# A change to a kernel

A Trainium2 kernel in Tile. Each change is traced through the code before it is run; then its result is given, and at the end why.

## The inputs

The reference program's inputs, by name, type and shape:

~~~text
x: float32 [32, 96, 56, 56]
L0_conv_w1: float32 [576, 96, 1, 1]
L0_conv_g1: float32 [576]
L0_conv_b1: float32 [576]
L0_conv_m1: float32 [576]
L0_conv_v1: float32 [576]
L0_conv_w2: float32 [576, 1, 3, 3]
L0_conv_g2: float32 [576]
L0_conv_b2: float32 [576]
L0_conv_m2: float32 [576]
L0_conv_v2: float32 [576]
L0_conv_se_w1: float32 [24, 576, 1, 1]
L0_conv_se_b1: float32 [24]
L0_conv_se_w2: float32 [576, 24, 1, 1]
L0_conv_se_b2: float32 [576]
L0_conv_w3: float32 [96, 576, 1, 1]
L0_conv_g3: float32 [96]
L0_conv_b3: float32 [96]
L0_conv_m3: float32 [96]
L0_conv_v3: float32 [96]
L1_conv_ln_g: float32 [2, 96]
L1_conv_ln_b: float32 [2, 96]
L1_conv_in_w: float32 [2, 96, 384]
L1_conv_conv_w: float32 [2, 192, 4]
L1_conv_conv_b: float32 [2, 192]
L1_conv_xproj_w: float32 [2, 192, 38]
L1_conv_dt_w: float32 [2, 6, 192]
L1_conv_dt_b: float32 [2, 192]
L1_conv_A_log: float32 [2, 192, 16]
L1_conv_Dp: float32 [2, 192]
L1_conv_out_w: float32 [2, 192, 96]
L1_conv_gp_w: float32 [96, 96]
L1_conv_gp_b: float32 [96]
L1_conv_fus_w: float32 [96, 192]
L1_conv_fus_b: float32 [96]
L1_conv_bn_g: float32 [96]
L1_conv_bn_b: float32 [96]
~~~

## The kernel

This version passes the check below. Parts that the changes do not touch are left out, as marked.

~~~python
from contextlib import ExitStack
import numpy as np
import concourse.bass as bass
import concourse.tile as tile
from concourse import bass_isa, mybir
from concourse._compat import with_exitstack
from concourse.masks import make_identity
F32 = mybir.dt.float32
AF = mybir.ActivationFunctionType
ALU = mybir.AluOpType
AX = mybir.AxisListType
PSUM = bass.MemoryType.PSUM
DRAM = bass.MemoryType.DRAM
EPS = 1e-5
B, C, H, W = 32, 96, 56, 56
L = H * W
HID, RED = 576, 24
NCT = 5
CTP = [128, 128, 128, 128, 64]
NL, NS, DIN, RANK, KC = 2, 16, 192, 6, 4
LC = 784
HB = LC // 2
NQ = L // LC
RB = HB // W
DG = 8
DB, SN = 32, 4
SG = NS // SN
NB = DIN // 64
NT = 2 * NB * SG
TK = 112
NK = LC // TK
# ... lines 32 to 38 left out
def conv_mamba_kernel(ctx, tc, a, out):
    nc = tc.nc
    v, s, g, pe, sp = nc.vector, nc.scalar, nc.gpsimd, nc.tensor, nc.sync
    const = ctx.enter_context(tc.tile_pool(name="const", bufs=1))
    dram = ctx.enter_context(tc.tile_pool(name="dram", bufs=1, space=DRAM))
    def halves(ap):
        return ap.rearrange("p (a l) -> p a l", a=2)
    x1d = [dram.tile([C, L], F32, name=f"x1d{b}", tag=f"x1d{b}") for b in range(B)]
    pred = [dram.tile([C, L], F32, name=f"pred{b}", tag=f"pred{b}") for b in range(B)]
    def load(name, shape):
        t = const.tile(list(shape), F32, name=name, tag=name)
        sp.dma_start(t, a[name])
        return t
    cp = load("cp", [C, NCP])
    epsc = const.tile([128, 1], F32, name="epsc", tag="epsc")
    v.memset(epsc, EPS)
    gpw = load("gpw", [C, C])
    fusw = load("fusw", [C, 2, C])
    g2 = const.tile([C, B], F32, name="g2", tag="g2")
    stats = const.tile([C, B * NQ * 2, 6], F32, name="stats", tag="stats")
    def bn_fold(pool, gam, bet, mean, var, p, n, name):
        inv = pool.tile([p, n], F32, name=f"inv{name}", tag=f"inv{name}")
        sh = pool.tile([p, n], F32, name=f"sh{name}", tag=f"sh{name}")
        s.activation(inv, var, AF.Sqrt, bias=epsc[:p])
# ... lines 63 to 67 left out
    with ExitStack() as ph:
        wts = ph.enter_context(tc.tile_pool(name="l0w", bufs=1))
        small = ph.enter_context(tc.tile_pool(name="l0s", bufs=2))
        xin = ph.enter_context(tc.tile_pool(name="l0x", bufs=3))
        hp3 = ph.enter_context(tc.tile_pool(name="l0hp", bufs=1))
        hid = ph.enter_context(tc.tile_pool(name="l0h", bufs=6))
        xo = ph.enter_context(tc.tile_pool(name="l0o", bufs=2))
        sps = ph.enter_context(tc.tile_pool(name="l0ps", bufs=2, space=PSUM))
        mm = ph.enter_context(tc.tile_pool(name="mm", bufs=3, space=PSUM))
        def banks(name):
            return mm.tile([128, 2, 512], F32, name=name, tag="mm")
        def loadw(name, shape):
            t = wts.tile(list(shape), F32, name=name, tag=name)
            sp.dma_start(t, a[name])
            return t
        hp = loadw("hp", [128, NCT, NHP])
        w1 = loadw("w1", [C, HID])
        w3 = loadw("w3", [128, NCT, C])
        sew1 = loadw("sew1", [128, NCT, RED])
        sew2 = loadw("sew2", [RED, NCT, 128])
        seb1 = loadw("seb1", [RED, 1])
        def fake_quant(w, p, shape, name):
            mx = small.tile([p, 1], F32, name=f"mx{name}", tag=f"mx{name}", bufs=1)
            sc = small.tile([p, 1], F32, name=f"sc{name}", tag=f"sc{name}", bufs=1)
            rs = small.tile([p, 1], F32, name=f"rs{name}", tag=f"rs{name}", bufs=1)
            q = small.tile([p, *shape], F32, name=f"q{name}", tag=f"q{name}", bufs=1)
            axis = AX.X if len(shape) == 1 else AX.XY
            v.tensor_reduce(mx, w, axis, ALU.max, apply_absolute_value=True)
            g.partition_all_reduce(sc, mx, p, bass_isa.ReduceOp.max)
            v.tensor_scalar(sc, sc, 1.0 / 127.0, None, ALU.mult)
            v.reciprocal(rs, sc)
            v.tensor_scalar(q, w, rs, None, ALU.mult)
            v.tensor_scalar(q, q, ROUND, ROUND, ALU.add, ALU.subtract)
            v.tensor_scalar(q, q, sc, None, ALU.mult)
# ... lines 102 to 106 left out
        inv1, sh1 = bn_fold(wts, hp[:, :, G1], hp[:, :, B1], hp[:, :, M1], hp[:, :, V1], 128, NCT, "1")
        inv2, sh2 = bn_fold(wts, hp[:, :, G2], hp[:, :, B2], hp[:, :, M2], hp[:, :, V2], 128, NCT, "2")
        inv3, sh3 = bn_fold(wts, cp[:, G3 : G3 + 1], cp[:, B3 : B3 + 1], cp[:, M3 : M3 + 1], cp[:, V3 : V3 + 1], C, 1, "3")
        ident = wts.tile([128, 128], F32, name="ident", tag="ident")
        make_identity(nc, ident)
        diag = {}
        for ct in sorted({ct for ct, _ in PE_HALVES}):
            d = wts.tile([128, 9, 128], F32, name=f"diag{ct}", tag=f"diag{ct}")
            for k in range(9):
                v.tensor_scalar(d[:, k, :], ident, hp[:, ct, TAP + k : TAP + k + 1], None, ALU.mult)
# ... lines 117 to 119 left out
        for i in range(NHB):
            t = hp3.tile([128, H + 2, W + 2], F32, name=f"hpad{i}", tag=f"hpad{i}")
            v.memset(t, 0.0)
            hpad.append(t)
        xs, h2s, pools = {}, {}, {}
        def load_x(b):
            xs[b] = xin.tile([C, L], F32, name=f"x{b}", tag="x")
            sp.dma_start(xs[b], a["x"][b])
        def expand(n):
            b, ct = divmod(n, NCT)
            p, hb = CTP[ct], hpad[n % NHB]
            for q in range(NQ):
                ps = banks(f"c1_{n}_{q}")
                for k in range(2):
                    c0 = q * LC + k * HB
                    pe.matmul(ps[:p, k, :HB], w1[:, ct * 128 : ct * 128 + p], xs[b][:, c0 : c0 + HB], start=True, stop=True)
                r0 = 1 + q * 2 * RB
                s.activation(
                    hb[:p, r0 : r0 + 2 * RB, 1 : W + 1].rearrange("p (a r) w -> p a r w", a=2),
                    ps[:p, :, :HB].rearrange("p a (r w) -> p a r w", w=W),
                    AF.Silu, bias=sh1[:p, ct : ct + 1], scale=inv1[:p, ct : ct + 1],
                )
        def depthwise(n):
            b, ct = divmod(n, NCT)
# ... lines 144 to 146 left out
            if ct == 0:
                pools[b] = small.tile([128, NCT, 4], F32, name=f"pool{b}", tag="pool", bufs=3)
            bias, scale = sh2[:p, ct : ct + 1], inv2[:p, ct : ct + 1]
            for half in range(2):
                c0 = half * (L // 2)
                if (ct, half) in PE_HALVES:
                    for q in range(NQ // 2):
                        ps = banks(f"dw_{n}_{half}_{q}")
                        for k in range(2):
                            r0 = half * (H // 2) + (2 * q + k) * RB
                            for t in range(9):
                                dy, dx = divmod(t, 3)
                                pe.matmul(
                                    ps[:p, k, :HB], diag[ct][:p, t, :p],
                                    hb[:p, r0 + dy : r0 + dy + RB, dx : dx + W],
                                    start=t == 0, stop=t == 8,
                                )
                        cq = c0 + q * LC
                        s.activation(halves(h2[:p, cq : cq + LC]), ps[:p, :, :HB], AF.Silu, bias=bias, scale=scale)
                else:
                    r0 = half * (H // 2)
                    acc = h2[:p, c0 : c0 + L // 2]
                    acc3 = acc.rearrange("p (r w) -> p r w", w=W)
                    for t in range(9):
                        dy, dx = divmod(t, 3)
                        src = hb[:p, r0 + dy : r0 + dy + H // 2, dx : dx + W]
                        tap = hp[:p, ct, TAP + t : TAP + t + 1]
                        if t == 0:
                            v.tensor_scalar(acc3, src, tap, None, ALU.mult)
                        else:
                            v.scalar_tensor_tensor(acc3, src, tap, acc3, ALU.mult, ALU.add)
                    s.activation(acc, acc, AF.Silu, bias=bias, scale=scale)
                v.tensor_reduce(pools[b][:p, ct, half : half + 1], h2[:p, c0 : c0 + L // 2], AX.X, ALU.add)
        def project(b):
            pool = pools.pop(b)
            hsum = small.tile([128, NCT], F32, name=f"hsum{b}", tag="hsum")
            for ct in range(NCT):
                p = CTP[ct]
                v.tensor_add(hsum[:p, ct : ct + 1], pool[:p, ct, 0:1], pool[:p, ct, 1:2])
            p1 = sps.tile([128, 512], F32, name=f"se1_{b}", tag="sps")
            for ct in range(NCT):
                p = CTP[ct]
                pe.matmul(p1[:RED, 0:1], sew1[:p, ct, :], hsum[:p, ct : ct + 1], start=ct == 0, stop=ct == NCT - 1)
            s1 = small.tile([RED, 1], F32, name=f"s1_{b}", tag="s1")
            s.activation(s1, p1[:RED, 0:1], AF.Silu, bias=seb1, scale=1.0 / L)
            p2 = sps.tile([128, 512], F32, name=f"se2_{b}", tag="sps")
            for ct in range(NCT):
                pe.matmul(p2[:, ct : ct + 1], sew2[:, ct, :], s1, start=True, stop=True)
            gate = small.tile([128, NCT], F32, name=f"gate{b}", tag="gate")
            v.tensor_add(gate, hp[:, :, SEB2], p2[:, :NCT])
            s.activation(gate, gate, AF.Sigmoid)
            w3s = small.tile([128, NCT, C], F32, name=f"w3s{b}", tag="w3s")
            for ct in range(NCT):
                v.tensor_scalar(w3s[:, ct, :], w3[:, ct, :], gate[:, ct : ct + 1], None, ALU.mult)
            xsum = small.tile([C, NQ], F32, name=f"xsum{b}", tag="xsum")
            for q in range(NQ):
                ps = banks(f"c3_{b}_{q}")
                for k in range(2):
                    c0 = q * LC + k * HB
                    for ct in range(NCT):
                        p = CTP[ct]
                        pe.matmul(
                            ps[:C, k, :HB], w3s[:p, ct, :], h2s[b * NCT + ct][:p, c0 : c0 + HB],
                            start=ct == 0, stop=ct == NCT - 1,
                        )
                x1 = xo.tile([C, LC], F32, name=f"x1_{b}_{q}", tag="x1")
                s.activation(halves(x1), ps[:C, :, :HB], AF.Identity, bias=sh3, scale=inv3)
                g.tensor_add(x1, x1, xs[b][:, q * LC : (q + 1) * LC])
                v.tensor_reduce(xsum[:, q : q + 1], x1, AX.X, ALU.add)
                sp.dma_start(x1d[b][:, q * LC : (q + 1) * LC], x1)
            xm = small.tile([C, 1], F32, name=f"xmean{b}", tag="xmean")
            v.tensor_reduce(xm, xsum, AX.X, ALU.add)
            p3 = sps.tile([128, 512], F32, name=f"gp1_{b}", tag="sps")
            pe.matmul(p3[:C, 0:1], gpw, xm, start=True, stop=True)
            gp = small.tile([C, 1], F32, name=f"gp{b}", tag="gp")
            s.activation(gp, p3[:C, 0:1], AF.Relu, bias=cp[:, GPB : GPB + 1], scale=1.0 / L)
            p4 = sps.tile([128, 512], F32, name=f"gp2_{b}", tag="sps")
            pe.matmul(p4[:C, 0:1], fusw[:, 1, :], gp, start=True, stop=True)
            s.activation(g2[:, b : b + 1], p4[:C, 0:1], AF.Identity, bias=cp[:, FUSB : FUSB + 1])
            xs.pop(b)
            for ct in range(NCT):
                h2s.pop(b * NCT + ct)
        load_x(0)
        load_x(1)
        expand(0)
        for n in range(B * NCT):
            if n + 1 < B * NCT:
                expand(n + 1)
            depthwise(n)
            b, ct = divmod(n, NCT)
            if ct == 0 and b > 0:
                project(b - 1)
            if ct == 0 and b > 0 and b + 1 < B:
                load_x(b + 1)
# ... lines 241 to 253 stand in the diff
            return pp.tile([128, 512], F32, name=name, tag="p")
        def wt(shape, tag, bufs, n):
# ... lines 256 to 266 stand in the diff
        v.tensor_reduce(rel, eye.rearrange("p (m s) -> p m s", s=SN), AX.X, ALU.add)
        def pieces():
            for m in range(DIN // DB):
                hc, c0 = divmod(m * DB, C)
                for h in range(2):
                    r0 = h * 64 + m % 2 * DB
                    yield slice(r0, r0 + DB), m // 2, h, slice(c0, c0 + DB), hc
        outw = wts.tile([128, NL, NB, C], F32, name="outw", tag="outwb")
        dp = wts.tile([128, NL, NB, 2], F32, name="dp", tag="dpb")
# ... lines 276 to 283 stand in the diff
        for j in range(SG):
            for m in range(DB // DG):
                pe.matmul(
                    ps[m * 32 : m * 32 + 32, j * NL * 2 * NB : (j + 1) * NL * 2 * NB], move[:, j].rearrange("p d s -> p (d s)"),
                    araw[:, :, m :: DB // DG], start=True, stop=True,
                )
        s.activation(acol, ps[:, : SG * NL * 2 * NB].rearrange("p (j i t) -> p j i t", j=SG, i=NL), AF.Exp)
# ... lines 291 to 299 stand in the diff
            pe.matmul(ps[: C + 1, : 2 * DIN], lnb[:, i, :], inw[:, i, :], start=True, stop=True)
            v.tensor_copy(inx[C : C + 1, i, :], ps[C : C + 1, :DIN])
            v.tensor_copy(wz[C : C + 1, i, :], ps[C : C + 1, DIN : 2 * DIN])
            gain = cp[:, LNG + i : LNG + i + 1]
            v.tensor_scalar(inx[:C, i, :], inw[:, i, :DIN], gain, None, ALU.mult)
            v.tensor_scalar(wz[:C, i, :], inw[:, i, DIN:], gain, None, ALU.mult)
            for h in range(2):
                cols = slice(h * C, h * C + C)
                ps, pb = bank(f"cw_{i}_{h}"), bank(f"cb_{i}_{h}")
                for o in range(KC + 1):
                    to = ps[: C + 1, o * C : o * C + C] if o < KC else pb[: C + 1, :C]
                    pe.matmul(to, dpc[:, i, h, o : o + 1].to_broadcast([C, C + 1]), eye[:C, :C], start=True, stop=True)
                v.tensor_mul(
                    wx[:, i, :, cols], ps[: C + 1, : KC * C].rearrange("p (o m) -> p o m", o=KC),
                    inx[:, i, cols].unsqueeze(1).to_broadcast([C + 1, KC, C]),
                )
                last_tap = wx[C : C + 1, i, KC - 1, cols]
                v.tensor_add(last_tap, last_tap, pb[C : C + 1, :C])
        wbc = wts.tile([128, NL, NB, 2, 2 * NS], F32, name="wbc", tag="wbc")
        g.memset(wbc, 0.0)
        wd = wts.tile([128, NL, NB, NB, 128], F32, name="wd", tag="wd")
        g.memset(wd, 0.0)
# ... lines 322 to 329 stand in the diff
                pe.matmul(ps[:RANK, i * C : i * C + C], xpw[:, i, h, :RANK], eye[:C, :C], start=True, stop=True)
            v.tensor_copy(xdt[:, :, h * C : h * C + C], ps[:RANK, : NL * C].rearrange("p (i m) -> p i m", i=NL))
            ps = bank(f"outt_{h}")
            pe.matmul(ps[:C, :C], oww[:, NL - 1, h, :], eye[:C, :C], start=True, stop=True)
            v.tensor_copy(outt[:, h * C : h * C + C], ps[:C, :C])
        for i in range(NL):
            for k in range(NB):
                ps = bank(f"wd_{i}_{k}")
                for h in range(2):
                    r = slice(h * 64, h * 64 + 64)
                    pe.matmul(ps[r, :DIN], xdt[:, i, k * 64 : k * 64 + 64], dtw[:, i, :], start=True, stop=True)
                    v.tensor_copy(wd[r, i, k, :, r], ps[r, :DIN].rearrange("p (k m) -> p k m", k=NB))
                v.tensor_scalar(dd[:, i, k, :], eye, dp[:, i, k, 1:2], None, ALU.mult)
        for k in range(NB):
            ps = bank(f"wf_{k}")
            for h in range(2):
                r = slice(h * 64, h * 64 + 64)
                pe.matmul(ps[r, :C], outt[:, k * 64 : k * 64 + 64], fusw[:, 0, :], start=True, stop=True)
            v.tensor_copy(outw[:, NL - 1, k, :], ps[:, :C])
        state = [wts.tile([128, NT], F32, name=f"state{i}", tag=f"state{i}") for i in range(NL)]
        xns = [[wts.tile([C + 1, KC - 1 + LC], F32, name=f"xn{i}{m}", tag=f"xn{i}{m}") for m in range(2)] for i in range(NL)]
# ... lines 351 to 494 stand in the diff
        def fetch(at):
            n, t = divmod(at, NT)
            if n >= len(units):
                return
            k, j, p = place(t)
            d = data[n]
            if j == 0:
                for tag in ("delta", "u"):
                    to = d[tag, k, p] = wt([128, LC], f"{tag}b", 4, f"{n}_{t}")
                    c0 = DB * (2 * k + p)
                    sp.dma_start(to, d[tag][c0 : c0 + DB, :].unsqueeze(1).to_broadcast([DB, SN, LC]))
            if k == 0 and p == 0:
                for m, tag in enumerate("BC"):
                    to = d[tag, j] = wt([128, LC], tag, 5, f"{n}_{t}")
                    c0 = m * NS + j * SN
                    sp.dma_start(to, d["bc"][c0 : c0 + SN, :].unsqueeze(0).to_broadcast([DB, SN, LC]))
        bxs, das, hhs, hcs, yps = {}, {}, {}, {}, {}
        def decay(at):
            n, t = divmod(at, NT)
            i, d = units[n][1], data[n]
            k, j, p = place(t)
            da = das[at] = dpool.tile([128, 1024], F32, name=f"da_{at}", tag="da")
            s.activation(da[:, :LC], d["delta", k, p], AF.Exp, scale=acol[:, j, i, 2 * k + p : 2 * k + p + 1])
            bx = bxs[at] = wt([128, LC], "bx", 3, at)
            v.tensor_mul(bx, d["u", k, p], d["B", j])
        def scan(at):
            n, t = divmod(at, NT)
            (c, i), d = units[n], data[n]
            k, j, p = place(t)
            hh = hhs[at] = wt([128, LC], "hh", 3, at)
            v.tensor_tensor_scan(
                hh, das.pop(at)[:, :LC], bxs.pop(at), state[i][:, t : t + 1] if c % NQ else 0.0, ALU.mult, ALU.add
            )
            hc = hcs[at] = wt([128, LC], "hc", 4, at)
            g.tensor_mul(hc, hh, d["C", j])
        def save(at):
            n, t = divmod(at, NT)
            c, i = units[n]
            hh = hhs.pop(at)
            if c % NQ + 1 < NQ:
                s.copy(state[i][:, t : t + 1], hh[:, LC - 1 : LC])
        def reduce(at):
            n, t = divmod(at, NT)
            i, d = units[n][1], data[n]
            k, j, p = place(t)
            if j == 0 and p == 0:
                yps[k] = ypool.tile([128, 512], F32, name=f"y_{n}_{k}", tag="y")
                pe.matmul(yps[k][:, :HB], dd[:, i, k, :], d["xc"][:, k, :], start=True, stop=False, skip_group_check=True)
            hc = hcs.pop(at)
            for h in range(2):
                r0 = h * 64 + p * DB
                pe.matmul(
# ... lines 547 to 591 stand in the diff
        mv = one.tile([C, 2], F32, name="mv", tag="mv")
        v.bn_aggr(mv, stats.rearrange("p n k -> p (n k)"))
        inv, sh = bn_fold(one, cp[:, BNG : BNG + 1], cp[:, BNB : BNB + 1], mv[:, 0:1], mv[:, 1:2], C, 1, "bn")
        for b in range(B):
            pre = last.tile([C, L], F32, name=f"lp{b}", tag="lp")
            res = last.tile([C, L], F32, name=f"lr{b}", tag="lr")
            sp.dma_start(pre, pred[b])
            sp.dma_start(res, x1d[b])
            s.activation(pre, pre, AF.Identity, bias=sh, scale=inv)
            v.tensor_add(res, res, pre)
            sp.dma_start(out[b], res)
def _layout(inp):
    f = {k: np.asarray(x) for k, x in inp.items()}
    l0 = {k[len("L0_conv_"):]: x for k, x in f.items() if k.startswith("L0_conv_")}
    l1 = {k[len("L1_conv_"):]: x for k, x in f.items() if k.startswith("L1_conv_")}
    def tiles(x):
        x = x.reshape(HID, -1)
        x = np.concatenate([x, np.zeros((NCT * 128 - HID, x.shape[1]), x.dtype)])
        return x.reshape(NCT, 128, -1).transpose(1, 0, 2)
    hidden = ["g1", "b1", "m1", "v1", "g2", "b2", "m2", "v2", "se_b2", "w2"]
    chans = [l0[k] for k in ("g3", "b3", "m3", "v3")] + [l1[k] for k in ("gp_b", "fus_b", "bn_g", "bn_b")]
    din = np.concatenate([l1["conv_w"]] + [l1[k][:, :, None] for k in ("conv_b", "dt_b", "Dp")], axis=2)
    at = np.arange(128)
    sel = np.zeros((C, NT // 2, 128), np.float32)
    for j in range(NT // 2):
        sel[DG * j + at % DG, j, at] = 1.0
    arrays = {
        "x": f["x"].reshape(B, C, L),
        "hp": np.concatenate([tiles(l0[k]) for k in hidden], axis=2),
        "w1": l0["w1"].reshape(HID, C).T,
        "w3": tiles(l0["w3"].reshape(C, HID).T),
        "sew1": tiles(l0["se_w1"].reshape(RED, HID).T),
        "sew2": tiles(l0["se_w2"]).transpose(2, 1, 0),
        "seb1": l0["se_b1"][:, None],
        "cp": np.concatenate([np.stack(chans, axis=1), l1["ln_g"].T, l1["ln_b"].T], axis=1),
        "gpw": l1["gp_w"].T,
        "fusw": l1["fus_w"].reshape(C, 2, C).transpose(2, 1, 0),
        "inw": l1["in_w"].transpose(1, 0, 2),
        "xpw": l1["xproj_w"].reshape(NL, 2, C, -1).transpose(2, 0, 1, 3),
        "dtw": l1["dt_w"].transpose(1, 0, 2),
        "outw": l1["out_w"].reshape(NL, 2, C, C).transpose(2, 0, 1, 3),
        "dp": din.reshape(NL, 2, C, -1).transpose(2, 0, 1, 3),
        "acol": l1["A_log"].reshape(NL, NT, DG, NS).transpose(3, 2, 0, 1).reshape(128, NL, NT),
        "cen": np.eye(C, dtype=np.float32) - np.float32(1.0 / C),
        "mean1": np.full((C, 1), 1.0 / C, np.float32),
        "eyek": np.eye(TK, dtype=np.float32),
        "sel": sel,
        "rel": sel.transpose(2, 1, 0),
    }
    return {k: np.ascontiguousarray(x) for k, x in arrays.items()}
def kernel(**inputs):
    import concourse.bacc as _bacc
    from concourse.bass_utils import run_bass_kernel_spmd as _run
    nc = _bacc.Bacc("TRN2", target_bir_lowering=False, num_devices=1)
    arrays, aps = {}, {}
    for name, x in _layout(inputs).items():
        arrays[f"in_{name}_dram"] = x
        aps[name] = nc.dram_tensor(f"in_{name}_dram", x.shape, mybir.dt.from_np(x.dtype), kind="ExternalInput").ap()
    out = nc.dram_tensor("out_0_dram", (B, C, L), F32, kind="ExternalOutput").ap()
    with tile.TileContext(nc) as tc:
        conv_mamba_kernel(tc, aps, out)
    r = _run(nc, [arrays], core_ids=[0])
    return r.results[0]["out_0_dram"].reshape(B, C, H, W)
~~~

## The check

Each version is built for the chip and then run in the instruction-level simulator with its race detector on. The run must end, and the outputs must be finite and agree with the reference within bounds. A version can fail by a data race, a semaphore race, a deadlock, NaN or inf, wrong values, a read of memory that it has not written, or a refusal by the build. The simulator fills memory that was never written with NaN and refuses most reads of bytes that still belong to an earlier tile. Tile gives a tile its slot at its first write; tiles of one tag take their slots in the order in which the code first writes them, while other ready work may be reordered; a deadlock over slots is found when the kernel is built. The race detector takes semaphore waits and drains, with what follows from them, as order. Queue order serves between TensorE's matmuls and transposes, except in the row-tile case below; on another engine it does not order a compute instruction's write after an earlier compute instruction's read, whatever the distance. It also counts as data races, when nothing orders them, two engines on one PSUM bank and 32-partition quadrant, reads included; two matmuls from different row tiles of one tiling mode into one bank and quadrant; and two Pool instructions in which different Q7 cores both read or both write the same 16 partitions, the cores being counted from each operand's start partition. A wait on an engine's compute instruction covers its earlier compute instructions. Most reads of SBUF or PSUM bytes last written under another tensor's name are refused, padding included.

## Change 1, to the kernel above

~~~diff
--- before.py
+++ after.py
@@ -241,13 +241,14 @@
         project(B - 1)
     with ExitStack() as ph:
         wts = ph.enter_context(tc.tile_pool(name="l1w", bufs=1))
-        work = ph.enter_context(tc.tile_pool(name="l1", bufs=1))
         dpool = ph.enter_context(tc.tile_pool(name="l1da", bufs=2, space=PSUM))
         ypool = ph.enter_context(tc.tile_pool(name="l1y", bufs=1, space=PSUM))
         pp = ph.enter_context(tc.tile_pool(name="l1p", bufs=3, space=PSUM))
         udram = ph.enter_context(tc.tile_pool(name="l1u", bufs=3, space=DRAM))
-        def loadw(name, shape):
-            t = wts.tile(list(shape), F32, name=name, tag=name)
+        init = ExitStack()
+        once = init.enter_context(tc.tile_pool(name="l1i", bufs=1))
+        def loadw(name, shape, pool=wts):
+            t = pool.tile(list(shape), F32, name=name, tag=name)
             sp.dma_start(t, a[name])
             return t
         def bank(name):
@@ -256,11 +257,11 @@
             return work.tile(shape, F32, name=f"{tag}_{n}", tag=tag, bufs=bufs)
         cen = loadw("cen", [C, C])
         mean1 = loadw("mean1", [C, 1])
-        inw = loadw("inw", [C, NL, 2 * DIN])
-        dtw = loadw("dtw", [RANK, NL, DIN])
-        xpw = loadw("xpw", [C, NL, 2, RANK + 2 * NS])
-        oww = loadw("outw", [C, NL, 2, C])
-        dpc = loadw("dp", [C, NL, 2, KC + 3])
+        inw = loadw("inw", [C, NL, 2 * DIN], once)
+        dtw = loadw("dtw", [RANK, NL, DIN], once)
+        xpw = loadw("xpw", [C, NL, 2, RANK + 2 * NS], once)
+        oww = loadw("outw", [C, NL, 2, C], once)
+        dpc = loadw("dp", [C, NL, 2, KC + 3], once)
         eye = wts.tile([128, 128], F32, name="eye", tag="eye")
         make_identity(nc, eye)
         rel = wts.tile([128, DB], F32, name="rel", tag="rel")
@@ -276,8 +277,8 @@
         for to, k, h, src, hc in pieces():
             sp.dma_start(outw[to, :, k, :], a["outw"][src, :, hc, :])
             sp.dma_start(dp[to, :, k, :], a["dp"][src, :, hc, KC + 1 : KC + 3])
-        araw = loadw("acol", [128, NL, NT])
-        move = wts.tile([128, SG, DG, SN], F32, name="move", tag="move")
+        araw = loadw("acol", [128, NL, NT], once)
+        move = once.tile([128, SG, DG, SN], F32, name="move", tag="move")
         v.tensor_copy(move, eye.rearrange("p (j s d) -> p j d s", j=SG, s=SN))
         acol = wts.tile([128, SG, NL, 2 * NB], F32, name="acol", tag="acolb")
         ps = bank("acol")
@@ -291,9 +292,9 @@
         v.tensor_scalar(acol, acol, -1.0, None, ALU.mult)
         wz = wts.tile([C + 1, NL, DIN], F32, name="wz", tag="wz")
         wx = wts.tile([C + 1, NL, KC, DIN], F32, name="wx", tag="wx")
-        lnb = wts.tile([C, NL, C + 1], F32, name="lnb", tag="lnb")
+        lnb = once.tile([C, NL, C + 1], F32, name="lnb", tag="lnb")
         v.memset(lnb, 0.0)
-        inx = wts.tile([C + 1, NL, DIN], F32, name="inx", tag="inx")
+        inx = once.tile([C + 1, NL, DIN], F32, name="inx", tag="inx")
         for i in range(NL):
             v.tensor_copy(lnb[:, i, C : C + 1], cp[:, LNB + i : LNB + i + 1])
             ps = bank(f"lnb_{i}")
@@ -322,8 +323,8 @@
         dd = wts.tile([128, NL, NB, 128], F32, name="dd", tag="dd")
         for to, k, h, src, hc in pieces():
             sp.dma_start(wbc[to, :, k, h, :], a["xpw"][src, :, hc, RANK:])
-        xdt = wts.tile([RANK, NL, DIN], F32, name="xdt", tag="xdt")
-        outt = wts.tile([C, DIN], F32, name="outt", tag="outt")
+        xdt = once.tile([RANK, NL, DIN], F32, name="xdt", tag="xdt")
+        outt = once.tile([C, DIN], F32, name="outt", tag="outt")
         for h in range(2):
             ps = bank(f"xdt_{h}")
             for i in range(NL):
@@ -351,144 +352,168 @@
         for i in range(NL):
             for m in range(2):
                 g.memset(xns[i][m][C : C + 1, :], 1.0)
+        init.close()
+        work = ph.enter_context(tc.tile_pool(name="l1", bufs=1))
         MAIN = "natural_log_exp_and_others"
+        nch = B * NQ
+        units = [(0, 0), (1, 0)]
+        for c in range(2, nch):
+            units += [(c, 0), (c - 2, 1)]
+        units += [(nch - 2, 1), (nch - 1, 1)]
+        data = [{} for _ in units]
         seqs = {}
-        def prepare(n, c, i, d):
+        def burst(banks, to, func, bias=None):
+            for k, ps in enumerate(banks):
+                s.activation(to[:, k, :], ps[:, :HB], func, bias=0.0 if bias is None else bias(k))
+            s.preload_act_table_set(MAIN)
+        def cols(h):
+            return slice(h * HB, h * HB + HB)
+        def prepare(n):
+            c, i = units[n]
             b, q = divmod(c, NQ)
-            if i == 0:
-                seq = seqs[c, 0] = wt([C, LC], "seq0", 2, n)
-                sp.dma_start(seq, x1d[b][:, q * LC : (q + 1) * LC])
-                yield
-            seq = seqs[c, i]
-            xm = wt([C, LC], "xm", 1, n)
-            sq = wt([C, LC], "sq", 1, n)
-            for h in range(2):
-                ps = bank(f"cen_{n}_{h}")
-                cols = slice(h * HB, h * HB + HB)
-                pe.matmul(ps[:C, :HB], cen, seq[:, cols], start=True, stop=True)
-                s.copy(xm[:, cols], ps[:C, :HB])
-                s.activation(sq[:, cols], ps[:C, :HB], AF.Square)
-                yield
-            ps = bank(f"var_{n}")
-            for k in range(NK):
-                pe.matmul(ps[:TK, k : k + 1], sq[:, k * TK : (k + 1) * TK], mean1, start=True, stop=True)
-            va = wt([TK, NK], "va", 1, n)
-            rs = wt([TK, NK], "rs", 1, n)
-            s.activation(va, ps[:TK, :NK], AF.Identity, bias=epsc[:TK])
-            s.activation(rs, va, AF.Ln)
-            s.activation(rs, rs, AF.Exp, scale=-0.5)
-            yield
-            nw = wt([TK, NK], "nw", 1, n)
-            g.tensor_mul(nw, rs, rs)
-            g.tensor_mul(nw, nw, va)
-            g.tensor_scalar(nw, nw, -0.5, 1.5, ALU.mult, ALU.add)
-            g.tensor_mul(rs, rs, nw)
-            xn = d["xn"] = xns[i][c % 2]
-            if q == 0:
-                g.memset(xn[:, : KC - 1], 0.0)
-            else:
-                s.copy(xn[:, : KC - 1], xns[i][(c - 1) % 2][:, LC:])
-            yield
-            for h in range(2):
-                ps = bank(f"rstd_{n}_{h}")
+            d = data[n]
+            def load():
+                if i == 0:
+                    seqs[c, 0] = wt([C, LC], "seq0", 2, n)
+                    sp.dma_start(seqs[c, 0], x1d[b][:, q * LC : (q + 1) * LC])
+            def center():
+                d["cen"] = [bank(f"cen_{n}_{h}") for h in range(2)]
+                for h in range(2):
+                    pe.matmul(d["cen"][h][:C, :HB], cen, seqs[c, i][:, cols(h)], start=True, stop=True)
+            def square(h):
+                if h == 0:
+                    d["xm"] = wt([C, LC], "xm", 1, n)
+                    d["sq"] = wt([C, LC], "sq", 1, n)
+                ps = d["cen"][h]
+                s.copy(d["xm"][:, cols(h)], ps[:C, :HB])
+                s.activation(d["sq"][:, cols(h)], ps[:C, :HB], AF.Square)
+            def variance():
+                ps = d["var"] = bank(f"var_{n}")
                 for k in range(NK):
-                    lo, hi = max(k * TK, h * HB), min((k + 1) * TK, h * HB + HB)
-                    if lo < hi:
-                        pe.matmul(
-                            ps[:C, lo - h * HB : hi - h * HB], rs[:, k : k + 1].to_broadcast([TK, C]),
-                            eye[:TK, lo - k * TK : hi - k * TK], start=True, stop=True,
-                        )
-                cols = slice(h * HB, h * HB + HB)
-                v.tensor_mul(xn[:C, KC - 1 + h * HB : KC - 1 + h * HB + HB], xm[:, cols], ps[:C, :HB])
-                yield
-            def into_halves(ps, weights, shift):
-                for j, (w, o) in enumerate(zip(weights, shift)):
+                    pe.matmul(ps[:TK, k : k + 1], d["sq"][:, k * TK : (k + 1) * TK], mean1, start=True, stop=True)
+            def root():
+                va = d["va"] = wt([TK, NK], "va", 1, n)
+                rs = d["rs"] = wt([TK, NK], "rs", 1, n)
+                s.activation(va, d["var"][:TK, :NK], AF.Identity, bias=epsc[:TK])
+                s.activation(rs, va, AF.Ln)
+                s.activation(rs, rs, AF.Exp, scale=-0.5)
+                xn = d["xn"] = xns[i][c % 2]
+                if q > 0:
+                    s.copy(xn[:, : KC - 1], xns[i][(c - 1) % 2][:, LC:])
+            def newton():
+                va, rs = d["va"], d["rs"]
+                nw = wt([TK, NK], "nw", 1, n)
+                g.tensor_mul(nw, rs, rs)
+                g.tensor_mul(nw, nw, va)
+                g.tensor_scalar(nw, nw, -0.5, 1.5, ALU.mult, ALU.add)
+                g.tensor_mul(rs, rs, nw)
+                if q == 0:
+                    g.memset(d["xn"][:, : KC - 1], 0.0)
+            def spread_root():
+                d["rstd"] = [bank(f"rstd_{n}_{h}") for h in range(2)]
+                for h in range(2):
+                    for k in range(NK):
+                        lo, hi = max(k * TK, h * HB), min((k + 1) * TK, h * HB + HB)
+                        if lo < hi:
+                            pe.matmul(
+                                d["rstd"][h][:C, lo - h * HB : hi - h * HB], d["rs"][:, k : k + 1].to_broadcast([TK, C]),
+                                eye[:TK, lo - k * TK : hi - k * TK], start=True, stop=True,
+                            )
+            def normalise():
+                for h in range(2):
+                    to = d["xn"][:C, KC - 1 + h * HB : KC - 1 + h * HB + HB]
+                    v.tensor_mul(to, d["xm"][:, cols(h)], d["rstd"][h][:C, :HB])
+            def conv(k, taps):
+                if taps[0] == 0:
+                    d["xs", k] = bank(f"xs_{n}_{k}")
+                ps = d["xs", k]
+                for o in taps:
                     for h in range(2):
                         pe.matmul(
-                            ps[h * 64 : h * 64 + 64, :HB], w, xn[:, o + h * HB : o + h * HB + HB],
-                            start=j == 0, stop=j == len(weights) - 1,
+                            ps[h * 64 : h * 64 + 64, :HB], wx[:, i, o, k * 64 : k * 64 + 64],
+                            d["xn"][:, o + h * HB : o + h * HB + HB], start=o == 0, stop=o == KC - 1,
                         )
-            def burst(banks, to, func, bias=None):
-                for k, ps in enumerate(banks):
-                    s.activation(to[:, k, :], ps[:, :HB], func, bias=0.0 if bias is None else bias(k))
-                s.preload_act_table_set(MAIN)
-            banks = []
-            for k in range(NB):
-                banks.append(bank(f"xs_{n}_{k}"))
-                m = slice(k * 64, k * 64 + 64)
-                into_halves(banks[-1], [wx[:, i, o, m] for o in range(KC)], range(KC))
-                yield
-            xc = d["xc"] = wt([128, NB, HB], "xc", 2, n)
-            burst(banks, xc, AF.Silu)
-            yield
-            banks = []
-            for k in range(NB):
-                banks.append(bank(f"z_{n}_{k}"))
-                into_halves(banks[-1], [wz[:, i, k * 64 : k * 64 + 64]], [KC - 1])
-            yield
-            z = d["z"] = wt([128, NB, HB], "z", 2, n)
-            burst(banks, z, AF.Silu)
-            yield
-            ps = bank(f"bc_{n}")
-            for k in range(NB):
-                pe.matmul(ps[:64, :HB], wbc[:, i, k].rearrange("p h m -> p (h m)"), xc[:, k, :], start=k == 0, stop=k == NB - 1)
-            bc = wt([64, HB], "bc", 1, n)
-            s.copy(bc, ps[:64, :HB])
-            bcd = d["bc"] = udram.tile([2 * NS, LC], F32, name=f"bcd_{n}", tag="bcd")
-            for h in range(2):
-                sp.dma_start(bcd[:, h * HB : h * HB + HB], bc[h * 32 : h * 32 + 32, :])
-            yield
-            banks = []
-            for m in range(NB):
-                banks.append(bank(f"dt_{n}_{m}"))
+            def silu_conv():
+                d["xc"] = wt([128, NB, HB], "xc", 2, n)
+                burst([d["xs", k] for k in range(NB)], d["xc"], AF.Silu)
+            def gate(k):
+                ps = d["zp", k] = bank(f"z_{n}_{k}")
+                for h in range(2):
+                    pe.matmul(
+                        ps[h * 64 : h * 64 + 64, :HB], wz[:, i, k * 64 : k * 64 + 64],
+                        d["xn"][:, KC - 1 + h * HB : KC - 1 + h * HB + HB], start=True, stop=True,
+                    )
+            def silu_gate():
+                d["z"] = wt([128, NB, HB], "z", 3, n)
+                burst([d["zp", k] for k in range(NB)], d["z"], AF.Silu)
+            def project_bc():
+                ps = d["bcp"] = bank(f"bc_{n}")
                 for k in range(NB):
-                    pe.matmul(banks[-1][:, :HB], wd[:, i, k, m, :], xc[:, k, :], start=k == 0, stop=k == NB - 1)
-                yield
-            delta = wt([128, NB, HB], "delta", 1, n)
-            burst(banks, delta, AF.Softplus, lambda k: dp[:, i, k, 0:1])
-            yield
+                    pe.matmul(ps[:64, :HB], wbc[:, i, k].rearrange("p h m -> p (h m)"), d["xc"][:, k, :], start=k == 0, stop=k == NB - 1)
+            def store_bc():
+                bc = wt([64, HB], "bc", 1, n)
+                s.copy(bc, d["bcp"][:64, :HB])
+                d["bc"] = udram.tile([2 * NS, LC], F32, name=f"bcd_{n}", tag="bcd")
+                for h in range(2):
+                    sp.dma_start(d["bc"][:, cols(h)], bc[h * 32 : h * 32 + 32, :])
+            def project_dt(m):
+                ps = d["dt", m] = bank(f"dt_{n}_{m}")
+                for k in range(NB):
+                    pe.matmul(ps[:, :HB], wd[:, i, k, m, :], d["xc"][:, k, :], start=k == 0, stop=k == NB - 1)
             def spread(tag, t):
                 to = d[tag] = udram.tile([DIN, LC], F32, name=f"{tag}d_{n}", tag=f"{tag}d")
                 for h in range(2):
-                    sp.dma_start(
-                        to[:, h * HB : h * HB + HB].rearrange("(k m) l -> m k l", k=NB), t[h * 64 : h * 64 + 64]
-                    )
-            u = wt([128, NB, HB], "u", 1, n)
-            v.tensor_mul(u, delta, xc)
-            spread("delta", delta)
-            spread("u", u)
-            yield
-        def finish(n, c, i, d):
+                    sp.dma_start(to[:, cols(h)].rearrange("(k m) l -> m k l", k=NB), t[h * 64 : h * 64 + 64])
+            def softplus():
+                d["dl"] = wt([128, NB, HB], "delta", 1, n)
+                burst([d["dt", k] for k in range(NB)], d["dl"], AF.Softplus, lambda k: dp[:, i, k, 0:1])
+                spread("delta", d["dl"])
+            def input_u():
+                u = wt([128, NB, HB], "u", 1, n)
+                v.tensor_mul(u, d["dl"], d["xc"])
+                spread("u", u)
+            return [
+                (3, load), (7, center), (8, lambda: square(0)), (9, lambda: square(1)), (10, variance), (11, root),
+                (12, newton), (15, spread_root), (16, normalise),
+                (17, lambda: conv(0, (0, 1))), (18, lambda: conv(0, (2, 3))),
+                (19, lambda: conv(1, (0, 1))), (20, lambda: conv(1, (2, 3))),
+                (21, lambda: conv(2, (0, 1))), (22, lambda: conv(2, (2, 3))),
+                (23, silu_conv), (24, lambda: gate(0)), (24, lambda: gate(1)), (25, lambda: gate(2)),
+                (26, silu_gate), (26, project_bc), (27, store_bc),
+                (35, lambda: project_dt(0)), (36, lambda: project_dt(1)), (37, lambda: project_dt(2)),
+                (39, softplus), (40, input_u),
+            ]
+        def finish(n):
+            c, i = units[n]
             b, q = divmod(c, NQ)
-            y = d["y"]
-            old = seqs.pop((c, i))
-            through = eye[:C, :C] if i + 1 < NL else fusw[:, 0, :]
-            banks = [bank(f"o_{n}_{h}") for h in range(2)]
-            for h in range(2):
-                pe.matmul(banks[h][:C, :HB], through, old[:, h * HB : h * HB + HB], start=True, stop=False)
-            for k in range(NB):
-                for h in range(2):
-                    r = slice(h * 64, h * 64 + 64)
-                    pe.matmul(banks[h][:C, :HB], outw[r, i, k, :], y[r, k, :], start=False, stop=k == NB - 1)
-            if i + 1 < NL:
-                seq = seqs[c, i + 1] = wt([C, LC], f"seq{i + 1}", 2, n)
-                for h in range(2):
-                    s.copy(seq[:, h * HB : h * HB + HB], banks[h][:C, :HB])
-                return
-            pre = wt([C, LC], "pre", 2, n)
-            for h in range(2):
-                s.activation(pre[:, h * HB : h * HB + HB], banks[h][:C, :HB], AF.Identity, bias=g2[:, b : b + 1])
-            yield
-            for h in range(2):
-                v.bn_stats(stats[:, 2 * c + h, :], pre[:, h * HB : h * HB + HB])
-            sp.dma_start(pred[b][:, q * LC : (q + 1) * LC], pre)
-        nch = B * NQ
-        units = [(0, 0)]
-        for c in range(1, nch):
-            units += [(c, 0), (c - 1, 1)]
-        units.append((nch - 1, 1))
-        data = [{} for _ in units]
-        AHEAD, LAG = 6, 3
+            d = data[n]
+            def project():
+                old = seqs.pop((c, i))
+                through = eye[:C, :C] if i + 1 < NL else fusw[:, 0, :]
+                banks = d["o"] = [bank(f"o_{n}_{h}") for h in range(2)]
+                for h in range(2):
+                    pe.matmul(banks[h][:C, :HB], through, old[:, cols(h)], start=True, stop=False)
+                for k in range(NB):
+                    for h in range(2):
+                        r = slice(h * 64, h * 64 + 64)
+                        pe.matmul(banks[h][:C, :HB], outw[r, i, k, :], d["y"][r, k, :], start=False, stop=k == NB - 1)
+            def store():
+                if i + 1 < NL:
+                    seq = seqs[c, i + 1] = wt([C, LC], f"seq{i + 1}", 3, n)
+                    for h in range(2):
+                        s.copy(seq[:, cols(h)], d["o"][h][:C, :HB])
+                    return
+                d["pre"] = wt([C, LC], "pre", 2, n)
+                for h in range(2):
+                    s.activation(d["pre"][:, cols(h)], d["o"][h][:C, :HB], AF.Identity, bias=g2[:, b : b + 1])
+            def count():
+                if i + 1 == NL:
+                    for h in range(2):
+                        v.bn_stats(stats[:, 2 * c + h, :], d["pre"][:, cols(h)])
+                    sp.dma_start(pred[b][:, q * LC : (q + 1) * LC], d["pre"])
+                data[n] = {}
+            return [(5, project), (6, store), (7, count)]
+        AHEAD, LAG = 6, 4
         def place(t):
             k, r = divmod(t, 2 * SG)
             return k, r // 2, r % 2
@@ -547,45 +572,39 @@
                     yps[k][r0 : r0 + DB, :HB], rel, hc[:, h * HB : h * HB + HB],
                     start=False, stop=j == SG - 1, skip_group_check=True,
                 )
+        def gated(at):
+            n, t = divmod(at, NT)
+            k, j, p = place(t)
             if j == SG - 1 and p == 1:
+                d = data[n]
                 if k == 0:
                     d["y"] = wt([128, NB, HB], "y", 2, n)
                 v.tensor_mul(d["y"][:, k, :], d["z"][:, k, :], yps.pop(k)[:, :HB])
+        total = len(units) * NT
+        todo = {}
+        for n in range(len(units)):
+            for t, step in prepare(n):
+                todo.setdefault((n - 2) * NT + t, []).append(step)
+            for t, step in finish(n):
+                todo.setdefault((n + 1) * NT + t, []).append(step)
         s.preload_act_table_set(MAIN)
         with tc.manual_schedule():
-            for _ in prepare(0, *units[0], data[0]):
-                pass
-            for at in range(AHEAD):
-                fetch(at)
-            total = len(units) * NT
-            tail = nxt = iter(())
-            for at in range(total + LAG):
+            for at in range(min(todo), total + NT):
                 n, t = divmod(at, NT)
-                if at < total:
-                    if t == 0:
-                        nxt = prepare(n + 1, *units[n + 1], data[n + 1]) if n + 1 < len(units) else iter(())
+                if 0 <= at < total:
                     decay(at)
-                if 1 <= at <= total:
+                if 0 <= at - LAG - 1 < total:
+                    gated(at - LAG - 1)
+                if 0 <= at - 1 < total:
                     scan(at - 1)
-                if 2 <= at < total + 2:
+                if 0 <= at - 2 < total:
                     save(at - 2)
-                if at >= LAG:
+                if 0 <= at - LAG < total:
                     reduce(at - LAG)
-                    m, r = divmod(at - LAG, NT)
-                    if r == NT - 1:
-                        tail = finish(m, *units[m], data[m])
-                if at >= total:
-                    continue
-                if t in (LAG, LAG + 1):
-                    next(tail, None)
-                elif t > LAG + 1:
-                    next(nxt, None)
-                if t == NT - AHEAD - 1:
-                    for _ in nxt:
-                        pass
-                fetch(at + AHEAD)
-            for _ in tail:
-                pass
+                for step in todo.get(at, ()):
+                    step()
+                if 0 <= at + AHEAD:
+                    fetch(at + AHEAD)
     with ExitStack() as ph:
         last = ph.enter_context(tc.tile_pool(name="last", bufs=3))
         one = ph.enter_context(tc.tile_pool(name="last1", bufs=1))
~~~

### Trace

**Step 1, the hunks.**
- 241 and 256: pool `work` is no longer opened here. An ExitStack `init` with SBUF pool `once` is added, and `loadw` gets a `pool` argument. `inw`, `dtw`, `xpw`, `oww` and `dpc` move to `once`.
- 276, 291 and 322: `araw`, `move`, `lnb`, `inx`, `xdt` and `outt` move to `once`.
- 351: `init.close()`, then `work` is opened. `units` pairs (c,0) with (c-2,1). `prepare` and `finish` return lists of (step, function). Tag "z" goes 2 to 3, "seq1" 2 to 3, "seq0" stays 2, and LAG goes 3 to 4.
- 547: `gated` is split from `reduce`. The `todo` map places prepare steps at `(n - 2) * NT + t` and finish steps at `(n + 1) * NT + t`. The loop begins at `min(todo)`.

**Step 2, the init pool.** Do the moved tiles outlive `init.close()`? `inw`, `xpw`, `dtw`, `oww` and `dpc` are read in the setup. `araw` and `move` feed the `acol` matmuls, `lnb` and `inx` feed `wx`, and `xdt` and `outt` feed `wd` and `outw`. The new prepare and finish read `cen`, `mean1`, `wx`, `wz`, `wbc`, `wd`, `dp`, `outw`, `eye`, `fusw`, `rel`, `dd` and `acol`, none of them from `once`. The pool leaves in stack order, before `work` is entered.

Space: `once` holds 3072 + 1536 + 608 + 1536 + 112 + 192 + 512 + 776 + 1536 + 1536 + 768 = 12184 B per partition. That leaves before `work`, which grows by one "z" of 3·392·4 = 4704 B and one "seq1" of 3136 B, 7840 B in all. The growth is smaller than what is given back.

**Step 3, unit order.** With NT = 2·3·4 = 24 and nch = 128, `units` starts (0,0), (1,0), (2,0), (0,1), (3,0), (1,1). For c ≥ 2, (c,0) has index 2c−2. (c,1) has index 2c+3 up to c = 125; the last two have 254 and 255.

Is `seqs[c, 1]` set before `center` reads it? For c = 0, `store` runs at 24 + 6 = 30, and `center` of unit 3 at 24 + 7 = 31. For c = 127 (units 252 and 255) the gap is again 3 units, so store again precedes center by one step. The order is right.

**Step 4, spread against fetch.** Prepare of unit n ends with `input_u` at (n−2)·24 + 40 = (n−1)·24 + 16. `fetch(at + AHEAD)` reaches unit n at (n−1)·24 + 18. For unit 0, `input_u` runs at −8 and `fetch(0)` at −6. The DRAM tiles are written before they are read.

**Step 5, PSUM tag "p", three slots.** The tags need 2·2 + 1 + 3 = 8 banks. Within one period, the steps of the older unit are appended first.
- At 0, 0 and 1: three z banks, read at 2 by `silu_gate`, which precedes `project_bc`.
- At 3: `store_bc`. At 5: two "o" banks, read at 6. At 7: two "cen" banks, read at 8 and 9.
- At 10: "var". At 11: `dt_0`, then `root` reads "var". At 12 and 13: `dt_1` and `dt_2`.
- At 15: `softplus` frees three, then `spread_root` takes two, read at 16.
- At 17 to 22: three "xs", read at 23.

At most three are alive, so this rotation by itself fits.

**Step 6, the other two-slot and three-slot tags.** "z" of unit n+3 is first written at (n+1)·24 + 26, after the last `gated` of unit n at (n+1)·24 + 4. "xc" of n+2 is written at n·24 + 23, and the last read of xc of n, in `reduce` with k = 2, is at n·24 + 20. "seq1" has stores at 30, 54, 78 and 126; the fourth needs the slot of c = 0, whose last read is `project` of unit 3 at 4·24 + 5 = 101. These hold.

**Step 7, tag "seq0", two slots.** The write is `seqs[c, 0] = wt([C, LC], "seq0", 2, n)` with `sp.dma_start(seqs[c, 0], ...)`, at (n−2)·24 + 3. The last read is in finish's `project`: `old = seqs.pop((c, i))`, then `pe.matmul(banks[h][:C, :HB], through, old[:, cols(h)], ...)`, at (n+1)·24 + 5.

By hand:
- Unit 0: written at −45, last read at 29.
- Unit 1: written at −21, last read at 53.
- Unit 2, (2,0): written at 3. It is the third tile of the tag.

The slot of unit 0 comes free only after step 29, while the third tile is wanted at step 3. Middle trip: unit 6 is loaded at 99 and takes the slot of unit 2, read last at 77, which is in order. Unit 4 is loaded at 51, and the slot of unit 1 is free only after 53, inverted as well. The steady state fits two slots, but the start, where three layer-0 units stand in a row, does not.

**Step 8, does the late slot only delay the load?** Under `tc.manual_schedule()` the code's order stands, so the load at step 3 would wait on `project` of unit 0, which comes after it. On SP, the fetches emitted from step 3 on, `fetch(9)` and later, queue behind the load. They bring in unit 0's remaining "delta", "u", "B" and "C", without which its `decay`, `scan`, `reduce` and `gated` cannot finish, so "y" is incomplete and `project` never runs.

Could other ready work be moved past the load? Tag "p" closes that too. Its tiles are first written in code order, and `cen_2_0` (step 7) precedes `o_0_0` (step 29). `cen_2_0` multiplies unit 2's "seq0", which needs the slot of unit 0, which needs the matmul into `o_0_0`, which must follow `cen_2_0` in the tag. The cycle closes without SP's queue order.

**Step 9, remaining places.** `count` replaces `data[n]` at (n+1)·24 + 7, after `gated` at +4 and `store` at +6. `gated(at − 5)` comes before `reduce(at − 4)`, so with one "y" PSUM slot the product reads `yps[k]` before the next k's matmul is issued. In finish the half-row groups `r` of 64 partitions share one "o" bank on TensorE from different row positions; the Trainium skill says TensorE writes from different row tiles into one bank can collide. Those matmuls stand in the passing kernel too, and the build fault comes earlier.

**Step 10, forecast.** The "seq0" cycle arises on every schedule and is met when slots are assigned, before simulation. No space or operand fault was found ahead of it. The version is expected to fail with a deadlock over the slots of "seq0", found at the build.

Verdict before the run: it deadlocks (chance of passing: 4 in 100).

### Result

The version deadlocked.

~~~text
DeadlockException: Deadlock detected!
Tile seq0_2_13301 (needed by I-13302, InstDMACopy from kernel.py::378) is waiting for a slot of tag 'seq0' of pool 'l1' (bufs=2); all of that tag's slots are held by seq0_0_13022, seq0_1_13120.
If the tiles on a line above must be live at the same time, raise bufs= for their tag or give some of them another tag.
  line 670, in kernel: with tile.TileContext(nc) as tc:
~~~

## Trying a fix

Steps 7 and 8 found it: the message's waiting seq0_2_13301 is unit 2's load at step 3, and the holders seq0_0_13022 and seq0_1_13120 are units 0 and 1, last read at 29 and 53. A repair must supply a third slot beyond bufs=2.

~~~diff
--- before.py
+++ after.py
@@ -375,5 +375,5 @@
             def load():
                 if i == 0:
-                    seqs[c, 0] = wt([C, LC], "seq0", 2, n)
+                    seqs[c, 0] = wt([C, LC], "seq0", 3, n)
                     sp.dma_start(seqs[c, 0], x1d[b][:, q * LC : (q + 1) * LC])
             def center():
~~~

With three slots unit 2 loads at once; unit 4 at 51 takes the slot freed at 29, unit 6 at 99 the one freed at 53, unit 8 at 147 the one freed at 77. The added 3136 B bring the growth of `work` to 10976 B, under the 12184 B given back. The other tags recount as fitting. A hidden race or a fault at the reused `once` space remains the main risk. Chance of passing: 88 in 100.

The patched version passed the check.

The run confirms that a third "seq0" slot removes the deadlock and that the space suffices; it does not test the stated slot times one by one, and the patched version was not run on a chip. The patch cures the fault and keeps every hunk of the change. It gives up 3136 B per partition and no overlap. The recount shows no other tag to mend. The try is too strict where it says that a repair must supply a third slot: the passing kernel holds with two, because it loads (2,0) later, but that is the order which the change set out to replace.

## Why change 1 failed

The message shows the first half of the rule: an SBUF or PSUM tile can first be written only when its tag has a free slot. The code shows the other half: when all of that tag's slots are held and the last reader of each must itself wait for that write, none comes free.

In the passing kernel, preparation ran one unit ahead and `units` began (0,0), (1,0), (0,1), so (2,0) was loaded after unit 0 was finished, and two slots were enough.

On a chip. The build stops while the instructions are being ordered, so no program exists and nothing reaches a chip.

The trace in hindsight. The forecast was right, by the right cause. Step 7 decided it, and its times recount.

Step 8 is false where it says the fetches from `fetch(9)` on bring unit 0's remaining "delta", "u", "B" and "C". "B" and "C" are fetched at t = 0, 2, 4 and 6, so only "delta" and "u" remain, at t = 9, 16 and 17. The cycle stands without them.

Step 8's claim that the code's order stands under `tc.manual_schedule()` was a guess, which the conclusion does not need, since the tag "p" argument closes the cycle without it. That argument is worked out from the code; the message gives only the slot wait.

Step 9 is false where it says the half-row groups share one "o" bank: `banks[h]` takes only the `r` of its own `h`, besides the `through` matmul. Those matmuls stand in the patched version too, which passed.

Step 2 is false in one detail: `rel` and `dd` are read in `reduce` and `acol` in `decay`, not in prepare and finish. None of them is in `once`, so its conclusion stands.

To carry over. When a change loads tiles further ahead or reorders units, work out for each tag the step of every first write and of the last read of the tile whose slot it takes, the first trips included: a steady state that fits two slots can still start with three alive.
